# A change to a kernel

A Trainium2 kernel in raw Bass. Each change is traced through the code before it is run; then its result is given, and at the end why.

## The inputs

From the reference program:

~~~python
kernel_name = 'mk_gnn_resnorm_d2_gnn_r32_d3fb3a'
~~~

The reference program's inputs, by name, type and shape:

~~~text
x: float32 [3125, 128]
src: int32 [103125]
dst: int32 [103125]
edge_attr_64: float32 [103125, 64]
edge_weight: float32 [103125]
L1_gnn_W_node: float32 [128, 128]
L1_gnn_W_edge: float32 [128, 64]
L1_gnn_a: float32 [4, 96]
~~~

## The kernel

This version passes the check below. Parts that the changes do not touch are left out, as marked.

~~~python
from contextlib import ExitStack
import numpy as np
import concourse.bass as bass
from concourse import mybir
F32, BF16, I32 = mybir.dt.float32, mybir.dt.bfloat16, mybir.dt.int32
ALU, ACT = mybir.AluOpType, mybir.ActivationFunctionType
AX = mybir.AxisListType
P = 128
N, D, E, DE = 3125, 128, 103125, 64
H, HD = 4, 32
NB = -(-N // P)
NL = N - (NB - 1) * P
NP = NB * P
NT = -(-E // P)
EL = E - (NT - 1) * P
TR = 7
RW = TR * P
RF, RL = divmod(E, RW)
RR = RF + 1
TP = RR * TR
BT = 2 * NB + 1
BTP = BT + 1
HT = BTP // 2
SLOTS = P * NB * BT
REC = 8
SG = 62
SH = SG // 2
NG = NT // SG
assert NG * SG == NT and RR <= P and BT == 51 and HT == 26
LAYERS = 3
GW = D + 2 * H
TBL = NP + 2 * P
EPS = 1e-5
MW = D + H + 1
BANK = 512
BPB = BANK // P
RING = 5
NQ = BTP // BPB
TI = -(-HT // BPB)
HR, MR = 3, 4
assert NB % RING == 0 and NB % 6 == 1
def banks_of(n):
    return [list(range(s, min(s + BPB, n))) for s in range(0, n, BPB)]
def before(n, ring):
    if n >= ring:
        return NQ + n - ring + 1
    return max(m for m in range(NQ) if m % ring == n) + 1
def build(nc, x, src, dst, edge_attr, edge_weight, w_node, w_edge, att, out):
    ctx = ExitStack()
    slots = nc.dram_tensor("slots", (SLOTS + P, REC), F32, kind="Internal").ap()
    g_x = [nc.dram_tensor(f"g_x{l}", (TBL, D), F32, kind="Internal").ap() for l in range(LAYERS + 1)]
    g_h = nc.dram_tensor("g_h", (TBL, GW), F32, kind="Internal").ap()
    g_max = nc.dram_tensor("g_max", (TBL, H), F32, kind="Internal").ap()
    g_sum = nc.dram_tensor("g_sum", (TBL, MW), F32, kind="Internal").ap()
    turned = nc.dram_tensor("turned", (NB, P, BTP, 2, P), BF16, kind="Internal").ap()
    adj = nc.dram_tensor("adj", (NB, P, NP), F32, kind="Internal").ap()
    with ctx:
        def sb(name, shape, dt, c=ctx):
            return c.enter_context(nc.sbuf_tensor(name, shape, dt))
        def sem(name):
            return ctx.enter_context(nc.semaphore(name))
        ident = sb("ident", [P, P], F32)
# ... lines 63 to 67 left out
        cur = sb("cur", [P, NB, D], F32)
        acc = sb("acc", [P, NB, D], F32)
# ... lines 70 to 81 left out
        xs = sb("xs", [P, NB, D], F32, early)
# ... lines 83 to 102 left out
            ea = sb("ea", [P, 2, SH, 2, DE], F32, c)
            eaT = sb("eaT", [P, 2, BANK], F32, c)
        with ExitStack() as c:
            r3 = sb("r3", [P, 2, HT, REC], F32, c)
            oh_d, oh_s = sb("oh_d", [P, 2, P, HT], BF16, c), sb("oh_s", [P, 2, P, HT], BF16, c)
            oh_w = sb("oh_w", [P, 2, 3, P, HT], BF16, c)
            loc = sb("loc", [P, 2, 2, HT], BF16, c)
            wsp = sb("wsp", [P, 2, 3, HT], BF16, c)
            wres = sb("wres", [P, 2, 2, HT], F32, c)
            arow = sb("arow", [P, NP], F32, c)
            tb = sb("tb", [P, 2, HT, 2, P], BF16, c)
        with ExitStack() as c:
            ablk = sb("ablk", [P, RING, NP], F32, c)
            stage = sb("stage", [P, RING, D], F32, c)
            curT = sb("curT", [P, NP], F32, c)
        early.close()
        with ExitStack() as c:
            hsp = sb("hsp", [P, NB, 3, D + 2 * H], BF16, c)
            r6 = sb("r6", [P, 3, BTP, REC], F32, c)
# ... lines 122 to 151 left out
            g_tmp = sb("g_tmp", [P, H, P], F32, c)
            g_a, g_b = sb("g_a", [P, GW], F32, c), sb("g_b", [P, GW], F32, c)
            g_old, g_msg, g_new = sb("g_old", [P, GW], F32, c), sb("g_msg", [P, GW], F32, c), sb("g_new", [P, GW], F32, c)
            g_s = sb("g_s", [P, 4, H], F32, c)
            g_m, g_e = sb("g_m", [P, NB, H], F32, c), sb("g_e", [P, NB, H], F32, c)
        g_num = ablk[:, 0:2, :].rearrange("p r n -> p (r n)")[:, 0:NB * MW].rearrange("p (b n) -> p b n", b=NB)
        hx = ablk[:, 0:2, :].rearrange("p r n -> p (r n)")[:, 0:NB * (D + 2 * H)].rearrange("p (b n) -> p b n", b=NB)
        HG, MG = (0, 1, 3), (7, 4)
        CUTS, DCUTS = (2, 4, 6), (2, 4, 6)
        bank = [ctx.enter_context(nc.psum_tensor(f"bank{i}", [P, BANK], F32)) for i in range(8)]
        names = """consts clears ld_idx ld_w ld_x zeroed ea0 ea1 first_ready base_ready ahead_bc
            ahead_ready base_ps wt_ps wt_sb eaT_ps eaT_sb se_ps se_free rec_se place_ready place_ps place_sb
            place_free rec_ready staged armed half0 half1 landed need_ready block_in upto_sb upto_ps edge_done
            r3a r3b r3_free0 r3_free1 oh_ready oh_used0 oh_used1 row_ps row_free row_sb diag_ps row_add adj_out
            a0 a1 a2 a3 a4 a_used0 a_used1 a_used2 a_used3 a_used4 stage_sb stage_free lay_ps lay_sb lay_T cur_sb
            x1_ready x1T_ps x1T_sb h_ps h_sb h_split
            r6_in0 r6_in1 r6_in2 rT_in0 rT_in1 rT_in2 r6_free d6_ready dlr_ready d16_ready turn_ps turn_sb turn_out0 turn_out1 at_ps at_sb atT_ps z_sb zT_ps zs_sb v_ps m_sb emn_sb mg_ps arg_sb ex_sb
            flag_ready bad_sb bad_ps key_bc2 g_init g_ld g_zeroed g_x0 g_keys g_bc g_in0 g_in1 g_in2 g_in3 g_in4 g_armed g_msgs g_arg g_ex g_tot g_news g_out
            g_done g_back g_backed g_hx g_hr g_fin g_emn
            hg_ps msg_sb msg_used num_free y_sb outs rs_var rs_std""".split()
        s = {n: sem(n) for n in names}
        e_rows = lambda t: t[0:RF * RW].rearrange("(r w) -> r w", w=RW)
        e_rest = lambda t: t[RF * RW:E].rearrange("(r w) -> r w", r=1)
        ANY_LAYERS = [("spmm", g_x[l], g_x[l + 1], 2) for l in range(LAYERS)]
        ANY_ATT = [("max", g_h, g_max, 3), ("sum", g_h, g_sum, 3)]
# ... lines 177 to 179 left out
        def _(sp):
# ... lines 181 to 184 left out
            for h in range(H):
                sp.dma_start(acat[h * HD:(h + 1) * HD, :, h], att[h, :].rearrange("(k d) -> d k", k=3),
                             allow_slow_non_contiguous=True).then_inc(s["ld_w"], 16)
            sp.dma_start(wn[:, :], w_node).then_inc(s["ld_w"], 16)
            for k in range(2):
                sp.dma_start(we2[:, k, :], w_edge).then_inc(s["ld_w"], 16)
            def load_attr(g, buf, tiles=SH, last=0):
                view = edge_attr[bass.ds(g * (SG * P), SG * P), :] if not last else None
                if view is not None:
# ... lines 194 to 196 left out
                else:
# ... lines 198 to 204 left out
                    e0 += (SH - 1) * P
                    sp.dma_start(ea[0:EL, buf, SH - 1, 1, :], edge_attr[e0:E, :]).then_inc(s[f"ea{buf}"], 16)
            load_attr(0, 0)
            load_attr(1, 1)
# ... lines 209 to 211 left out
            sp.dma_start(xs[:, 0:NB - 1, :], x[0:(NB - 1) * P, :].rearrange("(b p) d -> p b d", p=P))\
                .then_inc(s["ld_x"], 16)
            sp.dma_start(xs[0:NL, NB - 1, :], x[(NB - 1) * P:N, :]).then_inc(s["ld_x"], 16)
            sp.dma_start(slots[0:SLOTS, :].rearrange("(p j t) f -> p j (t f)", p=P, j=NB),
                         zrec[:, :].rearrange("p (o n) -> p o n", o=1).broadcast_to([P, NB, BT * REC]))\
                .then_inc(s["zeroed"], 16)
            sp.dma_start(slots[SLOTS:SLOTS + P, :], zrec[:, 0:REC]).then_inc(s["zeroed"], 16)
            with sp.Fori(1, NG // 2) as g2:
                for buf in range(2):
                    sp.wait_ge(s["eaT_ps"], (g2 * 2 + (buf - 1)) * -(-SH // BPB))
                    load_attr(g2 * 2 + buf, buf)
            sp.wait_ge(s["eaT_ps"], (NG - 2) * -(-SH // BPB))
            load_attr(NG - 1, 0, last=1)
            all_slots = slots[0:SLOTS, :].rearrange("(p t) f -> p (t f)", p=P)
            def fast_layers():
                sp.wait_ge(s["need_ready"], 1)
                sp.wait_ge(s["edge_done"], 2)
                with sp.Fori(0, NB) as j:
                    sp.wait_ge(s["landed"], sp.value_load(need[0:1, bass.ds(j, 1)], min_val=1, max_val=2 * NG))
                    sp.sem_inc(s["block_in"], 1)
                    for c in range(2):
                        sp.wait_ge(s[f"r3_free{c}"], j + 1)
                        n = HT if c == 0 else HT - 1
                        sp.dma_start(r3[:, c, 0:n, :].rearrange("p t f -> p (t f)"),
                                     all_slots[:, bass.ds(j * (BT * REC) + c * HT * REC, n * REC)])\
                            .then_inc(s["r3a" if c == 0 else "r3b"], 16)
                for n in ("adj_out", "turn_out0", "turn_out1"):
                    sp.wait_ge(s[n], 16 * NB)
                with sp.Fori(0, LAYERS * NB // RING) as r:
                    for u in range(RING):
                        sp.wait_ge(s[f"a_used{u}"], r + 1)
                        sp.dma_start(ablk[:, u, :], adj[bass.ds((r % (NB // RING)) * RING + u, 1), :, :]
                                     .rearrange("o p n -> (o p) n")).then_inc(s[f"a{u}"], 16)
            def any_layers():
                sp.wait_ge(s["g_init"], 5)
                for a, t in ((g_src, src), (g_dst, dst)):
                    sp.dma_start(a[:, 0:NT - 1], t[0:(NT - 1) * P].rearrange("(t p) -> p t", p=P),
                                 allow_slow_non_contiguous=True).then_inc(s["g_ld"], 16)
                    sp.dma_start(a[0:EL, NT - 1:NT], t[(NT - 1) * P:E].rearrange("(p o) -> p o", o=1))\
                        .then_inc(s["g_ld"], 16)
                for t in g_x + [g_h, g_max, g_sum]:
                    w = t.shape[1]
                    sp.dma_start(t.rearrange("(p r) w -> p r w", p=P), g_zero[:, 0:w].rearrange("p (o w) -> p o w", o=1)
                                 .broadcast_to([P, TBL // P, w])).then_inc(s["g_zeroed"], 16)
                sp.wait_ge(s["g_zeroed"], 16 * (LAYERS + 4))
                sp.wait_ge(s["ld_x"], 64)
                sp.dma_start(g_x[0][0:NP, :].rearrange("(b p) d -> p b d", p=P), xs[:, :, :]).then_inc(s["g_x0"], 16)
                sp.wait_ge(s["g_done"], LAYERS * NT + 1)
                for l in range(LAYERS):
                    sp.dma_start(ablk[:, l, :].rearrange("p (b d) -> p b d", b=NB),
                                 g_x[l + 1][0:NP, :].rearrange("(b p) d -> p b d", p=P)).then_inc(s["g_back"], 16)
            def any_attention():
                sp.wait_ge(s["g_hx"], 1)
                sp.dma_start(g_h[0:NP, :].rearrange("(b p) d -> p b d", p=P), hx).then_inc(s["g_hr"], 16)
                sp.wait_ge(s["g_done"], len(passes) * NT + 1)
                sp.wait_ge(s["g_hr"], 16)
                sp.dma_start(g_num, g_sum[0:NP, :].rearrange("(b p) d -> p b d", p=P)).then_inc(s["g_fin"], 16)
                sp.dma_start(g_m[:, :, :], g_max[0:NP, :].rearrange("(b p) d -> p b d", p=P)).then_inc(s["g_fin"], 16)
            def fast_attention():
                sp.wait_ge(s["h_split"], 1)
                def load(j, n, b, turns=True):
                    sp.wait_ge(s["r6_free"], n + 1)
                    sp.dma_start(r6[:, b, 0:BT, :].rearrange("p t f -> p (t f)"),
                                 all_slots[:, bass.ds(j * (BT * REC), BT * REC)]).then_inc(s[f"r6_in{b}"], 16)
                    if turns:
                        sp.wait_ge(s["hg_ps"], (n + 1) * NQ)
                        for c in range(2):
                            sp.dma_start(rT[:, b, c * HT:(c + 1) * HT, :, :].rearrange("p t k n -> p (t k n)"),
                                         turned[bass.ds(j, 1), :, c * HT:(c + 1) * HT, :, :]
                                         .rearrange("o p t k n -> (o p) (t k n)")).then_inc(s[f"rT_in{b}"], 16)
# ... lines 282 to 302 left out
        def _(pool):
            pool.memset(src_i[:, :], -1).then_inc(s["clears"], 1)
            pool.memset(dst_i[:, :], NP - 1).then_inc(s["clears"], 1)
            pool.memset(acat[:, :, :], 0.0).then_inc(s["clears"], 1)
            pool.memset(zrec[:, :], 0.0).then_inc(s["clears"], 1)
            c = s["consts"]
            pool.memset(w_r[:, :], 0.0).then_inc(c, 1)
            pool.memset(ident[:, :], 0.0).then_inc(c, 1)
            pool.memset(identb[:, :], 0.0).then_inc(c, 1)
            pool.memset(ones[:, :], 1.0).then_inc(c, 1)
            pool.memset(upper[:, :], 1.0).then_inc(c, 1)
            pool.memset(xs[:, NB - 1, :], 0.0).then_inc(c, 1)
            pool.memset(trash[:, 1:2], 1.0).then_inc(c, 1)
            pool.memset(zerob[:, :], 0.0).then_inc(c, 1)
# ... lines 317 to 325 left out
                               pattern=[[0, 1]], channel_multiplier=-1).then_inc(c, 1)
            pool.iota(trash[:, 0:1], pattern=[[0, 1]], base=SLOTS, channel_multiplier=1,
                      allow_small_or_imprecise_dtypes=True).then_inc(c, 1)
            pool.iota(iota_n[:, :], pattern=[[1, P]], base=1, channel_multiplier=0,
                      allow_small_or_imprecise_dtypes=True).then_inc(c, 1)
            pool.iota(iota_nt[:, :, :], pattern=[[1, P], [0, BTP]], base=1, channel_multiplier=0,
                      allow_small_or_imprecise_dtypes=True).then_inc(c, 1)
            pool.wait_ge(s["zeroed"], 32)
            pool.wait_ge(s["rec_ready"], 1)
            def scatter(g, k):
                pool.tensor_copy(st_rec[:, k, :, :], rec[:, bass.ds(g * SG + k * SH, SH), :]).then_inc(s["staged"], 1)
                pool.tensor_copy(st_slot[:, k, :], slot_i[:, bass.ds(g * SG + k * SH, SH)]).then_inc(s["staged"], 1)
                pool.wait_ge(s["staged"], g * 4 + (2 * k + 2))
                pool.sem_inc(s["armed"], 1)
                for u in range(SH):
                    pool.indirect_dma_start(
                        out=slots, out_offset=bass.IndirectOffsetOnAxis(ap=st_slot[:, k, u:u + 1], axis=0),
                        in_=st_rec[:, k, u, :], in_offset=None).then_inc(s[f"half{k}"], 16)
            def fast_scatter():
                pool.wait_ge(s["rec_se"], 2)
                for k in range(2):
                    scatter(0, k)
                with pool.Fori(1, NG) as g:
                    pool.wait_ge(s["rec_se"], g + 2)
                    for k in range(2):
                        pool.wait_ge(s[f"half{k}"], g * (16 * SH))
                        pool.sem_inc(s["landed"], 1)
                        scatter(g, k)
                for k in range(2):
                    pool.wait_ge(s[f"half{k}"], NG * 16 * SH)
                    pool.sem_inc(s["landed"], 1)
            def any_tiles(k):
                kind, table, result, gathers = passes[k]
                n0 = k * NT
                with pool.Fori(0, NT) as t:
                    pool.wait_ge(s["g_keys"], t + (n0 + 1))
                    pool.sem_inc(s["g_armed"], 1)
                    def gather(rows, t_, col, w):
                        pool.indirect_dma_start(out=rows[:, 0:w], out_offset=None, in_=t_,
                                                in_offset=bass.IndirectOffsetOnAxis(ap=g_ki[:, col:col + 1], axis=0))\
                            .then_inc(s[f"g_in{k}"], 16)
                    gather(g_a, table, 0, table.shape[1])
                    if kind == "max":
                        gather(g_b, g_h, 1, GW)
                    elif kind == "sum":
                        gather(g_b, g_max, 1, H)
                    gather(g_old, result, 1, result.shape[1])
                    pool.wait_ge(s["g_news"], t + (n0 + 1))
                    pool.sem_inc(s["g_armed"], 1)
                    pool.indirect_dma_start(out=result, out_offset=bass.IndirectOffsetOnAxis(ap=g_so[:, 0:1], axis=0),
                                            in_=g_new[:, 0:result.shape[1]], in_offset=None).then_inc(s["g_out"], 16)
                    pool.wait_ge(s["g_out"], t * 16 + (n0 + 1) * 16)
                    pool.sem_inc(s["g_done"], 1)
            def any_layers():
                pool.wait_ge(s["edge_done"], 2)
                pool.memset(g_src[:, :], NP).then_inc(s["g_init"], 1)
                pool.memset(g_dst[:, :], NP).then_inc(s["g_init"], 1)
                pool.memset(g_zero[:, :], 0.0).then_inc(s["g_init"], 1)
                pool.memset(g_low[:, :], 1.0).then_inc(s["g_init"], 1)
                pool.iota(g_trash[:, :], pattern=[[0, 1]], base=NP + P, channel_multiplier=1,
                          allow_small_or_imprecise_dtypes=True).then_inc(s["g_init"], 1)
                pool.wait_ge(s["g_init"], 5)
                pool.affine_select(out=g_low[:, :], in_=g_low[:, :], compare_op=ALU.is_ge, fill=0.0, base=-1,
# ... lines 389 to 393 left out
            def any_attention():
                pool.wait_ge(s["g_hr"], 16)
                for k in range(LAYERS, len(passes)):
                    any_tiles(k)
# ... lines 398 to 405 left out
        def _(pe):
# ... lines 407 to 421 left out
            NC = len(chunks)
# ... lines 423 to 443 left out
            pe.wait_ge(s["bad_sb"], 1)
            pe.matmul(bank[3][:, 0:P], ones[:, :], diag[:, :], start=True, stop=True).then_inc(s["key_bc2"], 1)
            pe.wait_ge(s["bad_sb"], 2)
            pe.matmul(bank[4][:, 0:1], ones[:, :], bad[:, 3:4], start=True, stop=True).then_inc(s["bad_ps"], 1)
            pe.wait_ge(s["place_ready"], 1)
            for n in range(4 * TR):
# ... lines 450 to 452 left out
                a = (rank, w_r, src1, dst1)[f]
                pe.transpose(bank[n % 2][:, 0:P], a[:, b * P:(b + 1) * P], ident[:, :]).then_inc(s["place_ps"], 1)
            pe.wait_ge(s["upto_sb"], 1)
            pe.matmul(bank[2][:, 0:NB], ones[:, :], upto[:, :], start=True, stop=True).then_inc(s["upto_ps"], 1)
            with pe.Fori(1, NG // 2) as g2:
                for buf in range(2):
                    group(g2 * 2 + buf, buf, (g2 + 1) * 32)
            group(NG - 1, 0, NG // 2 * 32 + 48)
            def fast_layers():
                groups = banks_of(NB)
                pe.wait_ge(s["rec_se"], NG + 1)
                NG7 = len(groups)
                RB = 4
                def turn(j, c):
                    for k in range(TI):
                        n = c * TI + k
                        pe.wait_ge(s["turn_sb"], j * (2 * TI) + (n + 1))
                        for u in range(BPB * k, min(HT, BPB * (k + 1))):
                            for v, rows in enumerate((oh_d, oh_s)):
                                w = (u - BPB * k) * 2 + v
                                m = pe.transpose(bank[5 + n % 2][:, :].bitcast(BF16)[:, w * P:(w + 1) * P],
                                                 rows[:, c, :, u], identb[:, :])
                        m.then_inc(s["turn_ps"], 1)
                with pe.Fori(0, NB) as j:
                    for i in range(NB):
                        g = i // BPB
                        if i % BPB == 0:
                            last = max(n for n in range(NG7) if n % RB == g) if g < RB else NG7 + g - RB
                            pe.wait_ge(s["row_free"], j * NG7 + (last + 1))
                        n = 0
                        for t in (2 * i, 2 * i + 1):
                            c, u = divmod(t, HT)
                            if u == 0:
                                pe.wait_ge(s["oh_ready"], j * 2 + (c + 1))
                            for k in range(3):
                                m = pe.matmul(bank[g % RB][:, i % BPB * P:(i % BPB + 1) * P], oh_d[:, c, :, u],
                                              oh_w[:, c, k, :, u], start=(n == 0), stop=(n == 5))
                                n += 1
                        if i == groups[g][-1]:
                            m.then_inc(s["row_ps"], 1)
                        elif 2 * i + 1 == HT - 1:
                            turn(j, 0)
                    pe.wait_ge(s["row_add"], j + 1)
                    for k in range(3):
                        m = pe.matmul(bank[7][:, 0:P], oh_d[:, 1, :, BT - 1 - HT], oh_w[:, 1, k, :, BT - 1 - HT],
                                      start=(k == 0), stop=(k == 2))
                    m.then_inc(s["diag_ps"], 1)
                    turn(j, 1)
                with pe.Fori(0, LAYERS) as l:
                    pe.wait_ge(s["row_sb"], NB * len(groups))
                    pe.wait_ge(s["turn_sb"], NB * (2 * TI) + 2)
                    pe.wait_ge(s["cur_sb"], l * len(groups) + 1)
                    for g, bs in enumerate(groups):
                        pe.matmul(bank[g][:, 0:len(bs) * P], zerob[:, 0:P], zerob[:, 0:len(bs) * P], start=True, stop=False)
                    with pe.Fori(0, NB // RING) as r:
                        for u in range(RING):
                            pe.wait_ge(s[f"a{u}"], (l * (NB // RING) + r + 1) * 16)
                            pe.wait_ge(s["stage_sb"], l * NB + r * RING + (u + 1))
                            for g, bs in enumerate(groups):
                                w = len(bs) * P
                                m = pe.matmul(bank[g][:, 0:w], stage[:, u, :], ablk[:, u, g * BANK:g * BANK + w],
# ... lines 514 to 518 left out
                    for g, bs in enumerate(groups):
                        pe.wait_ge(s["lay_sb"], l * len(groups) + (g + 1))
                        for k, b in enumerate(bs):
                            m = pe.transpose(bank[g][:, k * P:(k + 1) * P], curT[:, b * P:(b + 1) * P], ident[:, :])
                        m.then_inc(s["lay_T"], 1)
            def any_tiles(k):
                kind = passes[k][0]
                w = {"spmm": D, "max": H * P, "sum": MW}[kind]
                n0 = k * NT
                with pe.Fori(0, NT) as t:
                    pe.wait_ge(s["g_keys"], t + (n0 + 1))
                    pe.matmul(bank[0][:, 0:P], ones[:, :], g_diag[:, 0, :], start=True, stop=True).then_inc(s["g_bc"], 1)
                    pe.wait_ge(s["g_msgs"], t + (n0 + 1))
                    if kind == "max":
                        m = pe.matmul(bank[1][:, :], ones[:, :], g_diag[:, :, :].rearrange("p h n -> p (h n)"), start=True, stop=True)
                    else:
                        m = pe.matmul(bank[1][:, 0:w], g_same[:, :], g_msg[:, 0:w], start=True, stop=True)
                    m.then_inc(s["g_tot"], 1)
            def any_layers():
                for k in range(LAYERS):
                    any_tiles(k)
            def any_attention():
                for k in range(LAYERS, len(passes)):
                    any_tiles(k)
# ... lines 543 to 554 left out
            W = D + 2 * H
# ... lines 556 to 566 left out
            def block_rows(j):
                return hsp[:, bass.ds(j, 1), :, :].rearrange("p o k n -> p (o k) n")
            def src_rows(t, j):
                return hsp[:, t // 2, :, :] if t < BT - 1 else block_rows(j)
            def gather_h(j, b, q):
                pe.wait_ge(s["msg_sb"], (j * NQ + before(q, HR)) * 2)
                for v in range(BPB):
                    t = BPB * q + v
                    if t < BT:
                        for k in range(3):
                            m = pe.matmul(bank[HG[q % HR]][:, v * P:(v + 1) * P], rT[:, b, t, 1, :],
                                          src_rows(t, j)[:, k, 0:D], start=(k == 0), stop=(k == 2))
                m.then_inc(s["hg_ps"], 1)
            def sum_dst(j, b, q):
                if q == 0:
                    pe.wait_ge(s["num_free"], j + 1)
                pe.wait_ge(s["d6_ready"], j * NQ + (2 * NQ + q + 1))
                pe.wait_ge(s["msg_sb"], (j * NQ + (NQ + q + 1)) * 2)
                for v in range(BPB):
                    t = BPB * q + v
                    if t < BT:
                        m = pe.matmul(bank[2][:, 0:MW], d6[:, q % MR, v, :], msg[:, q % MR, v, :],
                                      start=(t == 0), stop=(t == BT - 1))
                m.then_inc(s["msg_used"], 1)
            def sums_of(j, b, lo, hi):
                for q in range(lo, hi):
                    if q < NQ:
                        gather_h(j, b, q)
                    if q >= HR - 1:
                        sum_dst(j, b, q - (HR - 1))
            def step(j, b, par, turn, sums=True):
                def sums_to(lo, hi):
                    if sums:
                        sums_of(j - 1, (b - 1) % 3, lo, hi)
# ... lines 601 to 634 left out
            def fast_attention():
                pe.sem_inc(s["hg_ps"], 3 * NQ)
                pe.sem_inc(s["msg_used"], NQ)
                step(0, 0, 0, 0, sums=False)
                with pe.Fori(0, NB // 6) as i:
                    for u in range(1, 7):
                        step(i * 6 + u, u % 3, u % 2, i * 2 + u // 3)
                sums_of(NB - 1, 0, 0, NQ + HR - 1)
# ... lines 643 to 647 left out
        def _(act):
            act.sem_inc(s["rec_se"], 1)
            act.sem_inc(s["row_free"], len(banks_of(NB)))
            act.sem_inc(s["turn_sb"], 2)
# ... lines 652 to 658 left out
            act.drain()
            act.nop().then_inc(s["wt_sb"], 1)
            NC = -(-SH // BPB)
            def group(g):
                for ci in range(NC):
                    act.wait_ge(s["eaT_ps"], g * NC + (ci + 1))
                    w = (min(SH, BPB * (ci + 1)) - BPB * ci) * P
                    act.copy(eaT[:, ci % 2, 0:w], bank[5 + ci % 2][:, 0:w]).then_inc(s["eaT_sb"], 1)
                act.wait_ge(s["se_ps"], g + 1)
                act.copy(rec[:, bass.ds(g * SG, SG), H:2 * H].rearrange("p (k u) f -> p u k f", k=2),
                         bank[7][:, 0:SH * 2 * H].rearrange("p (u k f) -> p u k f", k=2, f=H)).then_inc(s["rec_se"], 1)
            with act.Fori(0, NG // 2) as g2:
                for b in range(2):
                    group(g2 * 2 + b)
            group(NG - 1)
            act.nop().then_inc(s["edge_done"], 1)
            def fast_layers():
                groups = banks_of(NB)
                NG7 = len(groups)
                def turn(j, c, first):
                    if not first:
                        act.wait_ge(s[f"turn_out{c}"], j * 16)
                    for k in range(TI):
                        act.wait_ge(s["turn_ps"], j * (2 * TI) + (c * TI + k + 1))
                        n = min(HT, BPB * (k + 1)) - BPB * k
                        act.copy(tb[:, c, BPB * k:BPB * k + n, :, :].rearrange("p t k n -> p (t k n)"),
                                 bank[5 + (c * TI + k) % 2][:, :].bitcast(BF16)[:, 0:n * 2 * P]).then_inc(s["turn_sb"], 1)
                    act.drain()
                    act.sem_inc(s[f"oh_used{c}"], 1)
                    act.wait_ge(s["turn_sb"], j * (2 * TI) + ((c + 1) * TI + 2))
                    act.dma_start(turned[bass.ds(j, 1), :, c * HT:(c + 1) * HT, :, :].rearrange("o p t k n -> (o p) (t k n)"),
                                  tb[:, c, :, :, :].rearrange("p t k n -> p (t k n)")).then_inc(s[f"turn_out{c}"], 16)
                def row(j, first=False):
                    if not first:
                        act.wait_ge(s["adj_out"], j * 16)
                    for g, bs in enumerate(groups):
                        if g == HT // 2 // BPB:
                            turn(j, 0, first)
                        act.wait_ge(s["row_ps"], j * NG7 + (g + 1))
                        act.copy(arow[:, g * BANK:g * BANK + len(bs) * P], bank[g % 4][:, 0:len(bs) * P])
                        act.drain()
                        act.nop().then_inc(s["row_free"], 1)
                        act.nop().then_inc(s["row_sb"], 1)
                    act.wait_ge(s["row_add"], j + 2)
                    act.dma_start(adj[bass.ds(j, 1), :, :].rearrange("o p n -> (o p) n"), arow[:, :])\
                        .then_inc(s["adj_out"], 16)
                    turn(j, 1, first)
                row(0, first=True)
                with act.Fori(1, NB) as j:
                    row(j)
                with act.Fori(0, LAYERS) as l:
                    act.wait_ge(s["cur_sb"], l * len(groups) + 1)
                    with act.Fori(0, NB // RING) as r:
                        for u in range(RING):
                            act.wait_ge(s[f"a_used{u}"], l * (NB // RING) + r + 1)
                            act.copy(stage[:, u, :], cur[:, bass.ds(r * RING + u, 1), :].rearrange("p o n -> p (o n)"))\
                                .then_inc(s["stage_sb"], 1)
                    for g, bs in enumerate(groups):
                        act.wait_ge(s["lay_ps"], l * len(groups) + (g + 1))
                        act.copy(curT[:, g * BANK:g * BANK + len(bs) * P], bank[g][:, 0:len(bs) * P]).then_inc(s["lay_sb"], 1)
            def any_attention():
                with act.Fori(0, NT) as t:
                    act.wait_ge(s["g_arg"], t + 1)
                    act.activation(g_s[:, 2, :], g_s[:, 1, :], ACT.Exp).then_inc(s["g_ex"], 1)
                act.wait_ge(s["g_fin"], 32)
                act.activation(g_e[:, :, :], g_m[:, :, :], ACT.Exp, scale=-1.0).then_inc(s["g_emn"], 1)
# ... lines 725 to 731 left out
            for g, bs in enumerate(groups):
                act.wait_ge(s["x1T_ps"], g + 1)
                act.copy(curT[:, g * BANK:g * BANK + len(bs) * P], bank[g][:, 0:len(bs) * P]).then_inc(s["x1T_sb"], 1)
            W = D + 2 * H
            for g in range(-(-NB // 3)):
                n = min(NB, 3 * g + 3) - 3 * g
                act.wait_ge(s["h_ps"], g + 1)
                act.copy(hx[:, 3 * g:3 * g + n, :].rearrange("p b n -> p (b n)"), bank[g % 8][:, 0:n * W]).then_inc(s["h_sb"], 1)
            act.wait_ge(s["h_split"], 1)
            def rows_of(j, par):
                act.wait_ge(s["d16_ready"], j + 1)
                for q in range(NQ):
                    act.wait_ge(s["msg_used"], j * NQ + before(q, MR))
                    act.copy(d6[:, q % MR, :, :], d16[:, par, :, BPB * q:BPB * (q + 1)].rearrange("p n t -> p t n"))\
                        .then_inc(s["d6_ready"], 1)
            def sums_of(j):
                act.wait_ge(s["msg_used"], (j + 2) * NQ)
                act.copy(acc[:, bass.ds(j, 1), :].rearrange("p o n -> p (o n)"), bank[2][:, 0:D])
                act.copy(dens[:, bass.ds(j, 1), :].rearrange("p o h -> p (o h)"), bank[2][:, D:MW])
                act.drain()
                act.sem_inc(s["num_free"], 1)
            def step(j, b, par, sums=True):
                if sums:
                    rows_of(j - 1, 1 - par)
                act.wait_ge(s["m_sb"], j + 1)
                act.activation(emn[:, bass.ds(j, 1), :].rearrange("p o h -> p (o h)"), mm[:, 0, :], ACT.Exp, scale=-1.0)\
                    .then_inc(s["emn_sb"], 1)
                if sums:
                    sums_of(j - 1)
                act.wait_ge(s["arg_sb"], j + 1)
                act.activation(ex[:, b, 0:BT, 0:H], me[:, 0:BT, :], ACT.Exp).then_inc(s["ex_sb"], 1)
            def fast_attention():
                act.sem_inc(s["num_free"], 1)
                act.sem_inc(s["d6_ready"], 2 * NQ)
                step(0, 0, 0, sums=False)
                with act.Fori(0, NB // 6) as i:
                    for u in range(1, 7):
                        step(i * 6 + u, u % 3, u % 2)
                rows_of(NB - 1, 0)
                sums_of(NB - 1)
# ... lines 772 to 778 left out
        def _(dve):
# ... lines 780 to 923 left out
            dve.drain()
            dve.nop().then_inc(s["need_ready"], 1)
            dve.nop().then_inc(s["edge_done"], 1)
            def fast_layers():
                dve.wait_ge(s["edge_done"], 2)
# ... lines 929 to 931 left out
                def one_hots(j, c):
                    dve.wait_ge(s["r3a" if c == 0 else "r3b"], j * 16 + 16)
                    r = r3[:, c, :, :]
                    dve.tensor_copy(loc[:, c, 0, :], r[:, :, 1])
                    dve.tensor_copy(loc[:, c, 1, :], r[:, :, 2])
                    dve.tensor_copy(wsp[:, c, 0, :], r[:, :, 0])
                    dve.drain()
                    dve.tensor_tensor(wres[:, c, 0, :], r[:, :, 0], wsp[:, c, 0, :], ALU.subtract)
                    dve.drain()
                    dve.nop().then_inc(s[f"r3_free{c}"], 1)
                    dve.tensor_copy(wsp[:, c, 1, :], wres[:, c, 0, :])
                    dve.drain()
                    dve.tensor_tensor(wres[:, c, 1, :], wres[:, c, 0, :], wsp[:, c, 1, :], ALU.subtract)
                    dve.drain()
                    dve.tensor_copy(wsp[:, c, 2, :], wres[:, c, 1, :])
                    dve.wait_ge(s[f"oh_used{c}"], j)
                    dve.tensor_tensor(oh_s[:, c, :, :], iota_h, tall(loc[:, c, 0, :]), ALU.is_equal)
                    dve.tensor_tensor(oh_d[:, c, :, :], iota_h, tall(loc[:, c, 1, :]), ALU.is_equal)
                    dve.drain()
                    for k in range(3):
                        dve.tensor_tensor(oh_w[:, c, k, :, :], oh_s[:, c, :, :], tall(wsp[:, c, k, :]), ALU.mult)
                    dve.drain()
                    dve.nop().then_inc(s["oh_ready"], 1)
                def add_diagonal(j):
                    dve.wait_ge(s["row_sb"], (j + 1) * len(banks_of(NB)))
                    dve.wait_ge(s["diag_ps"], j + 1)
                    a = arow[:, bass.ds(j * P, P)]
                    dve.tensor_tensor(a, a, bank[7][:, 0:P], ALU.add)
                    dve.drain()
                    dve.nop().then_inc(s["row_add"], 1)
                one_hots(0, 0)
                one_hots(0, 1)
                with dve.Fori(1, NB) as j:
                    one_hots(j, 0)
                    add_diagonal(j - 1)
                    one_hots(j, 1)
                add_diagonal(NB - 1)
                groups = banks_of(NB)
                NGR = len(groups)
                dve.tensor_copy(cur[:, :, :], xs[:, :, :])
                dve.tensor_scalar(acc[:, :, :], xs[:, :, :], 2.0, None, ALU.mult)
                dve.drain()
                dve.nop().then_inc(s["cur_sb"], 1)
                for l in range(LAYERS):
                    for g, bs in enumerate(groups):
                        n = len(bs)
                        dve.wait_ge(s["lay_T"], l * NGR + (g + 1))
                        dve.tensor_copy(cur[:, bs[0]:bs[0] + n, :].rearrange("p b n -> p (b n)"), bank[g][:, 0:n * P])
                        dve.tensor_tensor(acc[:, bs[0]:bs[0] + n, :].rearrange("p b n -> p (b n)"),
                                          acc[:, bs[0]:bs[0] + n, :].rearrange("p b n -> p (b n)"), bank[g][:, 0:n * P], ALU.add)
                        dve.drain()
                        dve.nop().then_inc(s["cur_sb"], 1)
            def any_tiles(k):
                kind = passes[k][0]
                n0 = k * NT
                gathers = passes[k][3]
                ia, ib = (g_dst, g_src) if kind == "spmm" else (g_src, g_dst)
                key, lead, shift, place = (g_key[:, c:c + 1] for c in range(4))
                with dve.Fori(0, NT) as t:
# ... lines 991 to 1104 left out
            RH = HT * H
            def take_records(b, turn):
                dve.wait_ge(s[f"r6_in{b}"], turn * 16 + 16)
                dve.tensor_copy(loc6[:, b, :], r6[:, b, :, 2])
                dve.tensor_copy(dlr[:, :, :], r6[:, b, :, 2:3].broadcast_to([P, BTP, H]))
                dve.drain()
                dve.sem_inc(s["dlr_ready"], 1)
            def one_hot(j, b, par):
                dve.wait_ge(s["d6_ready"], j * NQ + NQ)
                dve.tensor_tensor(d16[:, par, :, :], iota_nt[:, :, :],
                                  loc6[:, b, :].rearrange("p (o t) -> p o t", o=1).broadcast_to([P, P, BTP]),
                                  ALU.is_equal).then_inc(s["d16_ready"], 1)
# ... lines 1117 to 1130 left out
            def sum_parts(b0, b1):
                for lo, hi, k in ((0, 40, b0), (40, BT, b1)):
                    dve.tensor_reduce(sc2[:, lo:hi, :], bank[k][:, 0:(hi - lo) * 3 * H]
                                      .rearrange("p (t k h) -> p t h k", k=3, h=H), AX.X, ALU.add)
                dve.drain()
            def step(j, b, par, after, sums=True):
                def msgs(lo, hi):
                    if sums:
                        messages(j - 1, (b - 1) % 3, lo, hi)
# ... lines 1140 to 1236 left out
INPUTS = ["x", "src", "dst", "edge_attr_64", "edge_weight", "L1_gnn_W_node", "L1_gnn_W_edge", "L1_gnn_a"]
def kernel(**inputs):
# ... lines 1239 to 1242 left out
    for name in INPUTS:
        a = np.ascontiguousarray(inputs[name])
        arrays[f"in_{name}"] = a
        args.append(nc.dram_tensor(f"in_{name}", a.shape, mybir.dt.from_np(a.dtype), kind="ExternalInput").ap())
    out = nc.dram_tensor("out", (N, D), F32, kind="ExternalOutput").ap()
# ... lines 1248 to 1251 left out
~~~

## The check

Each version is built for the chip and then run in the instruction-level simulator with its race detector on. The run must end, and the outputs must be finite and agree with the reference within bounds. A version can fail by a data race, a semaphore race, a deadlock, NaN or inf, wrong values, a read of memory that it has not written, or a refusal by the build. The simulator fills memory that was never written with NaN and refuses most reads of bytes that still belong to an earlier tile. The race detector takes semaphore waits and drains, with what follows from them, as order. Queue order serves between TensorE's matmuls and transposes, except in the row-tile case below; on another engine it does not order a compute instruction's write after an earlier compute instruction's read, whatever the distance. It also counts as data races, when nothing orders them, two engines on one PSUM bank and 32-partition quadrant, reads included; two matmuls from different row tiles of one tiling mode into one bank and quadrant; and two Pool instructions in which different Q7 cores both read or both write the same 16 partitions, the cores being counted from each operand's start partition. A wait on an engine's compute instruction covers its earlier compute instructions. Most reads of SBUF or PSUM bytes last written under another tensor's name are refused, padding included.

## Change 1, to the kernel above

~~~diff
--- before.py
+++ after.py
@@ -37,6 +37,7 @@
 RING = 5
 NQ = BTP // BPB
 TI = -(-HT // BPB)
+RB = 3
 HR, MR = 3, 4
 assert NB % RING == 0 and NB % 6 == 1
 def banks_of(n):
@@ -109,7 +110,8 @@
             loc = sb("loc", [P, 2, 2, HT], BF16, c)
             wsp = sb("wsp", [P, 2, 3, HT], BF16, c)
             wres = sb("wres", [P, 2, 2, HT], F32, c)
-            arow = sb("arow", [P, NP], F32, c)
+            arow0 = sb("arow0", [P, NP], F32, c)
+            xst = sb("xst", [P, 2, D], F32, c)
             tb = sb("tb", [P, 2, HT, 2, P], BF16, c)
         with ExitStack() as c:
             ablk = sb("ablk", [P, RING, NP], F32, c)
@@ -158,11 +160,15 @@
         hx = ablk[:, 0:2, :].rearrange("p r n -> p (r n)")[:, 0:NB * (D + 2 * H)].rearrange("p (b n) -> p b n", b=NB)
         HG, MG = (0, 1, 3), (7, 4)
         CUTS, DCUTS = (2, 4, 6), (2, 4, 6)
+        cols = lambda a: a[:, :, :].rearrange("p b d -> p (b d)")
+        arow = (arow0[:, :], cols(cur))
+        y1 = cols(acc)
         bank = [ctx.enter_context(nc.psum_tensor(f"bank{i}", [P, BANK], F32)) for i in range(8)]
         names = """consts clears ld_idx ld_w ld_x zeroed ea0 ea1 first_ready base_ready ahead_bc
             ahead_ready base_ps wt_ps wt_sb eaT_ps eaT_sb se_ps se_free rec_se place_ready place_ps place_sb
             place_free rec_ready staged armed half0 half1 landed need_ready block_in upto_sb upto_ps edge_done
-            r3a r3b r3_free0 r3_free1 oh_ready oh_used0 oh_used1 row_ps row_free row_sb diag_ps row_add adj_out
+            r3a r3b r3_free0 r3_free1 oh_ready oh_used0 oh_used1 row_ps row_free row_sb diag_ps row_add adj_out0 adj_out1
+            xst_sb l1_ps l1_free
             a0 a1 a2 a3 a4 a_used0 a_used1 a_used2 a_used3 a_used4 stage_sb stage_free lay_ps lay_sb lay_T cur_sb
             x1_ready x1T_ps x1T_sb h_ps h_sb h_split
             r6_in0 r6_in1 r6_in2 rT_in0 rT_in1 rT_in2 r6_free d6_ready dlr_ready d16_ready turn_ps turn_sb turn_out0 turn_out1 at_ps at_sb atT_ps z_sb zT_ps zs_sb v_ps m_sb emn_sb mg_ps arg_sb ex_sb
@@ -235,9 +241,12 @@
                         sp.dma_start(r3[:, c, 0:n, :].rearrange("p t f -> p (t f)"),
                                      all_slots[:, bass.ds(j * (BT * REC) + c * HT * REC, n * REC)])\
                             .then_inc(s["r3a" if c == 0 else "r3b"], 16)
-                for n in ("adj_out", "turn_out0", "turn_out1"):
-                    sp.wait_ge(s[n], 16 * NB)
-                with sp.Fori(0, LAYERS * NB // RING) as r:
+                sp.wait_ge(s["adj_out0"], 16 * (NB - NB // 2))
+                sp.wait_ge(s["adj_out1"], 16 * (NB // 2))
+                for c in range(2):
+                    sp.wait_ge(s[f"turn_out{c}"], 16 * NB)
+                sp.wait_ge(s["l1_ps"], (NB + 1) * len(banks_of(NB)))
+                with sp.Fori(0, (LAYERS - 1) * NB // RING) as r:
                     for u in range(RING):
                         sp.wait_ge(s[f"a_used{u}"], r + 1)
                         sp.dma_start(ablk[:, u, :], adj[bass.ds((r % (NB // RING)) * RING + u, 1), :, :]
@@ -332,7 +341,7 @@
                       allow_small_or_imprecise_dtypes=True).then_inc(c, 1)
             pool.wait_ge(s["zeroed"], 32)
             pool.wait_ge(s["rec_ready"], 1)
-            def scatter(g, k):
+            def scatter(g, k, before_landed=None):
                 pool.tensor_copy(st_rec[:, k, :, :], rec[:, bass.ds(g * SG + k * SH, SH), :]).then_inc(s["staged"], 1)
                 pool.tensor_copy(st_slot[:, k, :], slot_i[:, bass.ds(g * SG + k * SH, SH)]).then_inc(s["staged"], 1)
                 pool.wait_ge(s["staged"], g * 4 + (2 * k + 2))
@@ -341,19 +350,19 @@
                     pool.indirect_dma_start(
                         out=slots, out_offset=bass.IndirectOffsetOnAxis(ap=st_slot[:, k, u:u + 1], axis=0),
                         in_=st_rec[:, k, u, :], in_offset=None).then_inc(s[f"half{k}"], 16)
+                    if u == 7 and before_landed is not None:
+                        pool.wait_ge(s[f"half{1 - k}"], before_landed)
+                        pool.sem_inc(s["landed"], 1)
             def fast_scatter():
                 pool.wait_ge(s["rec_se"], 2)
-                for k in range(2):
-                    scatter(0, k)
+                scatter(0, 0)
+                scatter(0, 1, 16 * SH)
                 with pool.Fori(1, NG) as g:
                     pool.wait_ge(s["rec_se"], g + 2)
-                    for k in range(2):
-                        pool.wait_ge(s[f"half{k}"], g * (16 * SH))
-                        pool.sem_inc(s["landed"], 1)
-                        scatter(g, k)
-                for k in range(2):
-                    pool.wait_ge(s[f"half{k}"], NG * 16 * SH)
-                    pool.sem_inc(s["landed"], 1)
+                    scatter(g, 0, g * (16 * SH))
+                    scatter(g, 1, (g + 1) * (16 * SH))
+                pool.wait_ge(s["half1"], NG * 16 * SH)
+                pool.sem_inc(s["landed"], 1)
             def any_tiles(k):
                 kind, table, result, gathers = passes[k]
                 n0 = k * NT
@@ -462,7 +471,6 @@
                 groups = banks_of(NB)
                 pe.wait_ge(s["rec_se"], NG + 1)
                 NG7 = len(groups)
-                RB = 4
                 def turn(j, c):
                     for k in range(TI):
                         n = c * TI + k
@@ -473,7 +481,15 @@
                                 m = pe.transpose(bank[5 + n % 2][:, :].bitcast(BF16)[:, w * P:(w + 1) * P],
                                                  rows[:, c, :, u], identb[:, :])
                         m.then_inc(s["turn_ps"], 1)
-                with pe.Fori(0, NB) as j:
+                def first_product(j, par):
+                    pe.wait_ge(s["row_add"], j + 2)
+                    pe.wait_ge(s["xst_sb"], j + 1)
+                    for g, bs in enumerate(groups):
+                        pe.wait_ge(s["l1_free"], j * NG7 + (g + NG7 - 1 if g >= 2 else (NG7 - g)))
+                        pe.matmul(bank[3 + g % 2][:, 0:len(bs) * P], xst[:, par, :],
+                                  arow[par][:, g * BANK:g * BANK + len(bs) * P], start=True, stop=True)\
+                            .then_inc(s["l1_ps"], 1)
+                def row(j, par, first=False):
                     for i in range(NB):
                         g = i // BPB
                         if i % BPB == 0:
@@ -492,16 +508,29 @@
                             m.then_inc(s["row_ps"], 1)
                         elif 2 * i + 1 == HT - 1:
                             turn(j, 0)
+                            if not first:
+                                first_product(j - 1, 1 - par)
                     pe.wait_ge(s["row_add"], j + 1)
                     for k in range(3):
                         m = pe.matmul(bank[7][:, 0:P], oh_d[:, 1, :, BT - 1 - HT], oh_w[:, 1, k, :, BT - 1 - HT],
                                       start=(k == 0), stop=(k == 2))
                     m.then_inc(s["diag_ps"], 1)
                     turn(j, 1)
-                with pe.Fori(0, LAYERS) as l:
-                    pe.wait_ge(s["row_sb"], NB * len(groups))
-                    pe.wait_ge(s["turn_sb"], NB * (2 * TI) + 2)
-                    pe.wait_ge(s["cur_sb"], l * len(groups) + 1)
+                pe.sem_inc(s["l1_ps"], NG7)
+                row(0, 0, first=True)
+                with pe.Fori(0, NB // 2) as i:
+                    row(i * 2 + 1, 1)
+                    row(i * 2 + 2, 0)
+                first_product(NB - 1, 0)
+                pe.wait_ge(s["l1_free"], (NB + 1) * NG7)
+                pe.wait_ge(s["row_sb"], NB * NG7)
+                pe.wait_ge(s["turn_sb"], NB * (2 * TI) + 2)
+                for g, bs in enumerate(groups):
+                    for k, b in enumerate(bs):
+                        m = pe.transpose(bank[g][:, k * P:(k + 1) * P], acc[:, b, :], ident[:, :])
+                    m.then_inc(s["lay_T"], 1)
+                with pe.Fori(0, LAYERS - 1) as l:
+                    pe.wait_ge(s["cur_sb"], (l + 1) * NG7)
                     for g, bs in enumerate(groups):
                         pe.matmul(bank[g][:, 0:len(bs) * P], zerob[:, 0:P], zerob[:, 0:len(bs) * P], start=True, stop=False)
                     with pe.Fori(0, NB // RING) as r:
@@ -688,26 +717,30 @@
                     act.wait_ge(s["turn_sb"], j * (2 * TI) + ((c + 1) * TI + 2))
                     act.dma_start(turned[bass.ds(j, 1), :, c * HT:(c + 1) * HT, :, :].rearrange("o p t k n -> (o p) (t k n)"),
                                   tb[:, c, :, :, :].rearrange("p t k n -> p (t k n)")).then_inc(s[f"turn_out{c}"], 16)
-                def row(j, first=False):
+                def row(j, par, turn_no, first=False):
                     if not first:
-                        act.wait_ge(s["adj_out"], j * 16)
+                        act.wait_ge(s["l1_ps"], j * NG7)
+                    act.copy(xst[:, par, :], xs[:, bass.ds(j, 1), :].rearrange("p o n -> p (o n)")).then_inc(s["xst_sb"], 1)
                     for g, bs in enumerate(groups):
                         if g == HT // 2 // BPB:
                             turn(j, 0, first)
                         act.wait_ge(s["row_ps"], j * NG7 + (g + 1))
-                        act.copy(arow[:, g * BANK:g * BANK + len(bs) * P], bank[g % 4][:, 0:len(bs) * P])
+                        act.copy(arow[par][:, g * BANK:g * BANK + len(bs) * P], bank[g % RB][:, 0:len(bs) * P])
                         act.drain()
                         act.nop().then_inc(s["row_free"], 1)
                         act.nop().then_inc(s["row_sb"], 1)
+                    turn(j, 1, first)
                     act.wait_ge(s["row_add"], j + 2)
-                    act.dma_start(adj[bass.ds(j, 1), :, :].rearrange("o p n -> (o p) n"), arow[:, :])\
-                        .then_inc(s["adj_out"], 16)
-                    turn(j, 1, first)
-                row(0, first=True)
-                with act.Fori(1, NB) as j:
-                    row(j)
-                with act.Fori(0, LAYERS) as l:
-                    act.wait_ge(s["cur_sb"], l * len(groups) + 1)
+                    act.dma_start(adj[bass.ds(j, 1), :, :].rearrange("o p n -> (o p) n"), arow[par])\
+                        .then_inc(s[f"adj_out{par}"], 16)
+                    if not first:
+                        act.wait_ge(s[f"adj_out{1 - par}"], turn_no * 16 + 16)
+                row(0, 0, 0, first=True)
+                with act.Fori(0, NB // 2) as i:
+                    row(i * 2 + 1, 1, i)
+                    row(i * 2 + 2, 0, i)
+                with act.Fori(0, LAYERS - 1) as l:
+                    act.wait_ge(s["cur_sb"], (l + 1) * NG7)
                     with act.Fori(0, NB // RING) as r:
                         for u in range(RING):
                             act.wait_ge(s[f"a_used{u}"], l * (NB // RING) + r + 1)
@@ -952,33 +985,50 @@
                         dve.tensor_tensor(oh_w[:, c, k, :, :], oh_s[:, c, :, :], tall(wsp[:, c, k, :]), ALU.mult)
                     dve.drain()
                     dve.nop().then_inc(s["oh_ready"], 1)
-                def add_diagonal(j):
-                    dve.wait_ge(s["row_sb"], (j + 1) * len(banks_of(NB)))
+                groups = banks_of(NB)
+                NGR = len(groups)
+                def add_diagonal(j, par):
+                    dve.wait_ge(s["row_sb"], (j + 1) * NGR)
                     dve.wait_ge(s["diag_ps"], j + 1)
-                    a = arow[:, bass.ds(j * P, P)]
+                    a = arow[par][:, bass.ds(j * P, P)]
                     dve.tensor_tensor(a, a, bank[7][:, 0:P], ALU.add)
                     dve.drain()
                     dve.nop().then_inc(s["row_add"], 1)
+                def sum_first(j, first=False):
+                    for g, bs in enumerate(groups):
+                        dve.wait_ge(s["l1_ps"], j * NGR + (NGR + g + 1))
+                        b, a = bank[3 + g % 2][:, 0:len(bs) * P], y1[:, g * BANK:g * BANK + len(bs) * P]
+                        if first:
+                            dve.tensor_copy(a, b).then_inc(s["l1_free"], 1)
+                        else:
+                            dve.tensor_tensor(a, a, b, ALU.add).then_inc(s["l1_free"], 1)
+                    dve.drain()
+                dve.sem_inc(s["l1_free"], NGR)
                 one_hots(0, 0)
                 one_hots(0, 1)
-                with dve.Fori(1, NB) as j:
+                def row(j, par, first=False):
                     one_hots(j, 0)
-                    add_diagonal(j - 1)
+                    add_diagonal(j - 1, 1 - par)
                     one_hots(j, 1)
-                add_diagonal(NB - 1)
-                groups = banks_of(NB)
-                NGR = len(groups)
-                dve.tensor_copy(cur[:, :, :], xs[:, :, :])
-                dve.tensor_scalar(acc[:, :, :], xs[:, :, :], 2.0, None, ALU.mult)
-                dve.drain()
-                dve.nop().then_inc(s["cur_sb"], 1)
+                    sum_first(j - 1, first)
+                row(1, 1, first=True)
+                row(2, 0)
+                with dve.Fori(1, NB // 2) as i:
+                    row(i * 2 + 1, 1)
+                    row(i * 2 + 2, 0)
+                add_diagonal(NB - 1, 0)
+                sum_first(NB - 1)
                 for l in range(LAYERS):
                     for g, bs in enumerate(groups):
                         n = len(bs)
                         dve.wait_ge(s["lay_T"], l * NGR + (g + 1))
-                        dve.tensor_copy(cur[:, bs[0]:bs[0] + n, :].rearrange("p b n -> p (b n)"), bank[g][:, 0:n * P])
-                        dve.tensor_tensor(acc[:, bs[0]:bs[0] + n, :].rearrange("p b n -> p (b n)"),
-                                          acc[:, bs[0]:bs[0] + n, :].rearrange("p b n -> p (b n)"), bank[g][:, 0:n * P], ALU.add)
+                        part = lambda a: a[:, bs[0]:bs[0] + n, :].rearrange("p b n -> p (b n)")
+                        dve.tensor_copy(part(cur), bank[g][:, 0:n * P])
+                        if l == 0:
+                            dve.scalar_tensor_tensor(out=part(acc), in0=part(xs), scalar=2.0, in1=bank[g][:, 0:n * P],
+                                                     op0=ALU.mult, op1=ALU.add)
+                        else:
+                            dve.tensor_tensor(part(acc), part(acc), bank[g][:, 0:n * P], ALU.add)
                         dve.drain()
                         dve.nop().then_inc(s["cur_sb"], 1)
             def any_tiles(k):
~~~

### Trace

1. Hunks in order.
- `RB = 3` becomes global.
- `arow` becomes `arow0`; `xst` [P,2,D] F32 is new (1024 bytes per partition).
- `arow = (arow0, cols(cur))` and `y1 = cols(acc)` are views of existing tensors.
- Semaphores `adj_out0/1`, `xst_sb`, `l1_ps`, `l1_free` are new.
- SP: new waits before the `ablk` loads, and one layer fewer.
- Pool: the `landed` wait moves to u == 7 of the next half.
- PE: banks 0-2 hold rows, banks 3-4 hold `first_product`; then block transposes of `acc`.
- ACT: `xst` copy, two row buffers, and the adj DMA after `turn(j,1)`.
- DVE: `add_diagonal(j, par)`, `sum_first`, and a layer 0 that writes `cur` and `acc`.

2. Scatter. Is `landed` still 2·NG in total, and is the staging safe? `scatter(0,1,16*SH)` gives 1, each g from 1 to NG-1 gives 2, and the tail gives 1, so the sum is 2·NG. `st_rec[:,0]` for g=1 is rewritten after `half0 >= 16*SH`, awaited inside scatter(0,1). `st_rec[:,1]` for g=1 is rewritten after `half1 >= 16*SH`, awaited inside scatter(1,0). Each threshold equals everything issued on that semaphore by then, so no partial count can meet it. Closed.

3. Row banks. There are 7 groups. For g<3, `last` is 6, 4, 5; the wait j*7+last+1 matches 7 initial increments plus those of row j-1. For g=3 the wait is j*7+7+1, which is group 0 of the same row freed. ACT reads `bank[g % RB]`. Banks 5, 6 (turn) and 7 (diagonal) are disjoint from these. Closed.

4. Product banks. `l1_free` starts at 7. Product j, g=0 needs bank 3 free from group 6 of product j-1: 7+7(j-1)+7 = 7j+7, and the code has NG7-0. g=1 needs group 5: 7j+6, matching. g=2 needs group 0 of the same product: 7j+8, and the code has 2+6 = 8. g=6 gives 7j+12, group 4 freed. DVE waits `l1_ps` at 7j+7+g+1, which includes the initial 7. Counts agree on the first, middle and last trips.

5. Deadlock in the new order? PE in row j runs `turn(j,0)`, then `first_product(j-1)`, which needs row_add of j-1. DVE gives it after one_hots(j,0), needing only row j-1's `row_sb` and `diag_ps`. Products g>=2 need sum_first(j-1), which comes after one_hots(j,1); that waits for `oh_used1` from ACT's turn(j-1,1). ACT now does that turn before its row_add wait. ACT row j waits `l1_ps >= 7j`, which is product j-2, done during row j-1 (row 1 is met by the initial 7). No cycle appears.

6. Row buffers inside the loop. ACT overwrites `arow[par]` in row j. Product j-2 is covered by `l1_ps`. The DMA of row j-2 is covered at the end of row j-1 by `act.wait_ge(s[f"adj_out{1 - par}"], turn_no * 16 + 16)`. For row 24 (buffer 0), the end of row 23 with turn_no 11 waits for 192, which is the twelve DMAs of rows 0, 2, ..., 22. Inside the loop this holds.

7. SBUF reuse by `ablk`, `stage`, `curT`. SP now waits adj_out0 at 13*16, adj_out1 at 12*16, both turn_outs and `l1_ps` at 26*7, so the loads follow PE's reads of `arow0`, `xst` and the one-hots. Stage begins 64000 bytes into the region, over `oh_w`; ACT writes it after `cur_sb >= 7`, which follows PE's row work. `curT` overlaps `arow0`, but is written after `lay_ps`, which follows the `a{u}` loads and therefore SP's adj_out0 wait. Closed. The whole space sum cannot be formed, and growth is 1 KiB.

8. The end of `cur` as a row buffer. Row 23 has par 1, so its DMA reads `arow[1]`, the whole of `cur`:
`act.dma_start(adj[bass.ds(j, 1), :, :]..., arow[par]).then_inc(s[f"adj_out{par}"], 16)`.
Then DVE at l=0 writes it: `dve.wait_ge(s["lay_T"], l * NGR + (g + 1))`, `dve.tensor_copy(part(cur), bank[g][:, 0:n * P])`. Does anything put that write after the DMA's read?
- Waits on adj_out1 at 12*16: ACT at the very end of row 24 (turn_no 11, 192), and SP before its `ablk` loads.
- ACT's last increments before its wait are `row_sb` of row 24, `turn_sb` and `oh_used1` of turn(24,1). All precede it. Its next instruction is `wait_ge(cur_sb, 7)`, so ACT publishes nothing after adj_out1 until DVE has finished writing all of `cur`.
- SP publishes only through `a0..a4`. PE waits for these inside the `LAYERS - 1` loop, after `cur_sb >= 7`.
- PE before `lay_T`: `l1_free >= 26*7`, `row_sb >= 175`, `turn_sb >= NB*(2*TI)+2`. None follows an adj_out1 wait at 12*16.
- DVE before the write: row_sb, diag_ps, l1_ps at the end, and `lay_T`. Those come from ACT before its wait and from PE as listed.

9. Could queue order serve instead? Turn DMAs of row 24 are issued by ACT after the row-23 DMA, but they use other semaphores, and DVE does not wait on their final values either. The Trainium skill's DMA page says completion is not FIFO per issuing engine, and that a wait on the DMA's own full count is the order a kernel has. So the read of `cur` by row 23's DMA and the DVE write in layer 0 are unordered. In the earlier version `arow` was separate and `cur` was never a DMA source here, so its copy needed no such wait. The printed PE and DVE code between these points is complete (the omitted 514-518 lie inside the later matmul loop). This is a write-after-read race on all columns of `cur`.

10. Remaining places. `acc` in layer 0: PE transposes the blocks of group g before lay_T g+1, and `scalar_tensor_tensor` writes those blocks afterwards; its only PSUM input is `bank[g]`, which is legal. Values: `xst` as stationary and the adjacency row as moving give [D, NP], summed over blocks, then transposed, which is layer 1. `sum_first(0)` copies, so `acc` needs no clearing.

11. ACT newly reads `xs` at row 0. No printed ACT line waits on `ld_x` or on `consts`. A transitive order through PE and DVE is possible, but those lines are left out, so this stays unsettled.

12. Weighing. The counts, banks and values hold. The certain fault is step 8: the only waits for row 23's DMA reach DVE after it overwrites `cur`. With a whole row of work between them the bytes would probably still be right, so values would not betray it, but a detector that counts only waits and drains would. The forecast is a data race on `cur`.

Verdict before the run: it fails with a data race (chance of passing: 12 in 100).

### Result

The version failed with a data race.

~~~text
RaceCondition: Single-core race (core 0)
WRITE(cur) without proper synchronization with prior op READ(cur) that updates adj_out1 to 192, but this WRITE only waited on adj_out1 >= 176. The prior op is SDMA packets on HWDGE queue of Activation (qActDynamicHW) engines 0,1,2,3,4,5,6,7,8,9,10,11,12,13,14,15 (#71 on engine 0).
Prior Instruction I-7248 : ACT DMACopy out=[dt.float32@adj_set:R[Activation_tmp_7246][[3200, 128], [1, 3200]], R64[Activation_bcreg1_lo:Activation_bcreg1_hi]] in=[dt.float32@cur_set:[[3200, 128], [1, 3200]], R64[Activation_bcreg1_lo:Activation_bcreg1_hi]] queue=qActDynamicHW mode=Copy oob_is_err=True cce_op=AluOpType.bypass single_packet=False ant_dge_precooked=True  update:S[adj_out1]+=16
Current Instruction I-8984 : DVE TensorCopy wait:S[lay_T]>=1 out=[dt.float32@cur_set:[[3200, 128], [1, 512]]] in=[dt.float32@bank0_set:[[512, 128], [1, 512]]] 
~~~

## Trying a fix

Step 8 found this fault. I-7248 is row 23's DMA, the twelfth on `adj_out1` (192), reading `cur`; I-8984 is group 0's layer-0 copy after `lay_T` >= 1. Its inherited 176 is ACT's wait closing row 22, eleven DMAs. DVE must wait for 192.

~~~diff
--- before.py
+++ after.py
@@ -1019,4 +1019,5 @@
                 add_diagonal(NB - 1, 0)
                 sum_first(NB - 1)
+                dve.wait_ge(s["adj_out1"], 16 * (NB // 2))
                 for l in range(LAYERS):
                     for g, bs in enumerate(groups):
~~~

The wait asks for 192, every increment that `adj_out1` ever gets, so all reads of `cur` end before any of the seven copies. Row 23's DMA needs only `row_add` and ACT's turns, which DVE has already served, so no cycle forms. No space is added. The remaining risk is a fault that the first one hid, such as the order of ACT's `xs` read, which rests on left-out lines; it comes earlier and drew no message. Chance of passing: 86 in 100.

The patched version passed the check.

The run confirms the cause and the wait. The count of 192 covers the DMA reads of `cur`; PE's reads of it in `first_product` were already ordered before the copies by `l1_ps` in `sum_first`. The run was made in the simulator and not on a chip. The patch cures the fault with one wait for all twelve DMAs. It gives up the overlap of row 23's DMA with the layer-0 copies and sums. A wait on PE before the `lay_T` transposes would serve too, but would hold the transposes as well. The order of ACT's `xs` read still rests on left-out lines.

## Why change 1 failed

Between a DMA that ACT issued and a write on DVE, the check takes only waits and drains, with what follows from them, as order, and the Trainium skill's DMA page says that only the full increment shows completion. A wait on the issuing engine orders another engine only if a later signal from it reaches that engine, directly or through others. Before the change, `arow` was a tensor of its own and no printed DMA of the rows read `cur`.

On a chip nothing orders the two either. A late DMA would put layer data into row block 23 of `adj`, which later layers load. A whole row of work lies between, so damage is probably rare; not run.

The trace in hindsight. The forecast was right, by the reported cause. Step 8 decided it by looking for the last DMA's wait on DVE's path, and step 9 rules out queue order.

The recount agrees: `l1_free` at 7j+7, 7j+6, 7j+8 and 7j+12; `landed` at 2·NG; 192 for the twelve even rows up to 22; 64000 bytes inside `oh_w`.

Step 11 rested on left-out lines. The patched version keeps the ACT read of `xs` and passes, so that doubt closes for the check. The scatter, bank, deadlock and `ablk` reuse findings of steps 2 to 7 are supported in the same way, since the repair leaves those lines alone.

To carry over. When a tensor takes a second role as a DMA source in a double buffer, follow the last DMA of each parity past the loop and find which engine waits for its full count before the first writer of the tensor's old role. A wait on the issuing engine helps a writer on another engine only if a signal sent after that wait reaches the writer, directly or through other engines.
